# A change to a kernel

A Trainium2 kernel in raw Bass. Each change is traced through the code before it is run; then its result is given, and at the end why.

## The kernel

This version passes the check below. Parts that the changes do not touch are left out, as marked.

~~~python
from contextlib import ExitStack
import concourse.bass as bass
from concourse import mybir
F32 = mybir.dt.float32
BF16 = mybir.dt.bfloat16
I32 = mybir.dt.int32
U32 = mybir.dt.uint32
U8 = mybir.dt.uint8
ALU = mybir.AluOpType
ACT = mybir.ActivationFunctionType
AX = mybir.AxisListType
P = 128
B, S, C = 128, 64, 128
TILES = B * S // P
GROUPS = TILES // 2
GT = 2 * P
# ... lines 17 to 19 left out
H0, D0 = 16, 8
PAIRS = H0 // 2
STRIPS = 4
# ... lines 23 to 26 left out
SLOT = 2 * P
LEAD = 2
FINAL_ROW = 2 * C + 16
X_CHUNKS = 4
def needed(count):
    return not isinstance(count, int) or count > 0
def settle(eng, passed):
    eng.sem_inc(passed, 1)
def within(t, n):
    return not isinstance(t, int) or 0 <= t < n
def rounds(eng, body, n, first=1, last=1, start=0):
    for i in range(start, start + first):
        body(i)
    with eng.Fori(start + first, n - last) as i:
        body(i)
    for i in range(n - last, n):
        body(i)
def opening(nc, A, R):
    n = TILES // X_CHUNKS
    with ExitStack() as ctx:
        sem = lambda name: R.semaphore(nc, "op_" + name)
        R.x_loaded = [sem(f"x{c}") for c in range(X_CHUNKS)]
        w_loaded, made, own_ready, st_done = sem("w_loaded"), sem("made"), sem("own_ready"), sem("st_done")
        spread_ready, bias_done, sharp_made = sem("spread_ready"), sem("bias_done"), sem("sharp_made")
        R.later_loaded = sem("later_loaded")
# ... lines 52 to 56 left out
        first = [(R.w0[n][:, :], A["a0_" + n]) for n in ("wk", "wq", "wv", "wo")]
        first += [(R.bv[:, :], A["a0_bv"]), (R.bq[:, :], A["a0_bq"]), (R.bk[:, :], A["a0_bk"]), (R.pad_i[:, :], A["pad"])]
        first += [(R.bo[:, u, :], A["a0_bo"].partition_broadcast(P)) for u in range(2)]
        later = [(R.w1[n][:, :], A["a1_" + n]) for n in ("wq", "wk", "wv", "wo")]
        for tag, (wr, br) in R.router.items():
            later += [(wr[:, :], A[tag + "_wr"]), (br[:, :], A[tag + "_br"].partition_broadcast(P))]
        R.later = len(later)
        @block.sync
        def _(sp):
            for c in range(X_CHUNKS):
                tiles = slice(c * n, (c + 1) * n)
# ... lines 68 to 80 left out
        def _(pool):
# ... lines 82 to 85 left out
            chained(2, pool.affine_select(out=R.ident[:, :], in_=R.ident[:, :], compare_op=ALU.not_equal, fill=1.0,
                                          base=0, pattern=[[-1, P]], channel_multiplier=1))
# ... lines 88 to 93 left out
            for s in range(STRIPS):
                rows = slice(s * P // STRIPS, (s + 1) * P // STRIPS)
                for c in range(2):
                    first_row = c * P // STRIPS
                    chained(9 + 4 * s + 2 * c, pool.affine_select(
                        out=R.causal[rows, c, :], in_=R.causal[rows, c, :], compare_op=ALU.is_ge, fill=BIG,
                        base=first_row, pattern=[[-1, S]], channel_multiplier=1))
                    chained(10 + 4 * s + 2 * c, pool.affine_select(
                        out=R.pick[rows, c, :], in_=R.pick[rows, c, :], compare_op=ALU.not_equal, fill=1.0,
                        base=first_row, pattern=[[-1, S]], channel_multiplier=1))
            chained(25, pool.iota(R.count[:, :], pattern=[[1, R.count.shape[1]]], base=0, channel_multiplier=0))
            chained(26, pool.memset(R.vx0[:, :, :, :, :, :], 0.0))
            for h in range(2):
                rows = slice(h * S, (h + 1) * S)
# ... lines 108 to 133 left out
class Deviations:
    def __init__(self, nc, ctx, R, tag, first, last):
        sem = lambda name: R.semaphore(nc, f"{tag}_{name}")
        self.R, self.tiles = R, slice(first, last)
        self.half = ctx.enter_context(nc.sbuf_tensor(tag + "_half", [P, last - first], F32))
        self.link, self.var_done, self.sd_done, self.ready = sem("link"), sem("var_done"), sem("sd_done"), sem("rstd_ready")
    def first_half(self, dve):
        R, half, link, t = self.R, self.half, self.link, self.tiles
        mean = lambda k: R.stats[:, t, 3 * k + 1]
        m2 = lambda k: R.stats[:, t, 3 * k + 2]
        dve.tensor_tensor(R.mean[:, t], mean(0), mean(1), ALU.add).then_inc(link, 1)
        dve.tensor_tensor(half[:, :], mean(0), mean(1), ALU.subtract).then_inc(link, 1)
        dve.tensor_tensor(R.rstd[:, t], m2(0), m2(1), ALU.add).then_inc(link, 1)
        dve.wait_ge(link, 3)
        dve.tensor_scalar(R.mean[:, t], R.mean[:, t], 0.5, None, ALU.mult).then_inc(link, 1)
        dve.tensor_tensor(half[:, :], half[:, :], half[:, :], ALU.mult).then_inc(link, 1)
        dve.tensor_scalar(R.rstd[:, t], R.rstd[:, t], 1.0 / C, None, ALU.mult).then_inc(link, 1)
        dve.wait_ge(link, 6)
        dve.scalar_tensor_tensor(R.rstd[:, t], half[:, :], 0.25, R.rstd[:, t], ALU.mult, ALU.add).then_inc(self.var_done, 1)
    def second_half(self, dve):
        R, t = self.R, self.tiles
        dve.wait_ge(self.sd_done, 1)
        dve.reciprocal(R.rstd[:, t], R.rstd[:, t]).then_inc(self.ready, 1)
        dve.wait_ge(self.ready, 1)
    def on_scalar(self, act):
        t = self.tiles
        act.wait_ge(self.var_done, 1)
# ... lines 161 to 172 stand in the diff
    def passes(body, first=0, last=LAST):
        for i in range(first, last + 1):
            body(i // 2, i % 2, i // 2)
    with ExitStack() as ctx:
        sb = lambda name, shape, dt=F32: ctx.enter_context(nc.sbuf_tensor("a0_" + name, shape, dt))
        ps = lambda name, shape: ctx.enter_context(nc.psum_tensor("a0_" + name, shape, F32))
        sem = lambda name: R.semaphore(nc, "a0_" + name)
        x_sb, ident, w = R.x, R.ident, R.w0
        ctxT = sb("ctxT", [P, 2, GT])
        xn, xnT = sb("xn", [P, 2, C]), sb("xnT", [P, GT])
        qx, kx = sb("qx", [P, 2, GT]), sb("kx", [P, 2, PER, GT])
        vx = R.vx0
        mx, rec = sb("mx", [P, 2, H0]), sb("rec", [P, 2, H0])
        pr = sb("pr", [P, 2, H0, S])
        prT = sb("prT", [P, 2, PAIRS, P])
        ao, aoT = sb("ao", [P, 2, H0, D0]), sb("aoT", [P, GT])
        K = Ranks(nc, ctx, A, R, N, max(CHUNKS))
        DEV = Deviations(nc, ctx, R, "n0b", TILES // X_CHUNKS, TILES)
# ... lines 191 to 197 stand in the diff
        ps_o = ps("ps_o", [P, 512])
# ... lines 199 to 205 stand in the diff
        st0_done, slots_done, table_ready = sem("st0_done"), sem("slots_done"), sem("table_ready")
        xn_ready, xb_done, xk_done, xnT_ready, kx_ready = (sem(n) for n in ("xn_ready", "xb_done", "xk_done", "xnT_ready", "kx_ready"))
        qv_done, qv_ready = sem("qv_done"), sem("qv_ready")
        s_done, mx_done, d_ready, p_ready = sem("s_done"), sem("mx_done"), sem("d_ready"), sem("p_ready")
        t_done, t_evac, o_done = sem("t_done"), sem("t_evac"), sem("o_done")
# ... lines 211 to 217 stand in the diff
            def load(G, g):
                if needed(G - 1):
                    sp.wait_ge(qv_done, G - 1)
                sp.dma_start(ctxT[:, g, :], A["ctxT"][:, bass.ds(GT * G, GT)]).then_inc(loaded[g], 16)
            def body(i):
                for g in range(2):
                    load(2 * i + g, g)
            rounds(sp, body, NG // 2, last=0)
            K.load_weights(sp, shared=False)
            sp.wait_ge(R.later_loaded, 16 * R.later)
# ... lines 228 to 230 left out
        def _(pool):
            def bias(G):
                pool.wait_ge(xn_ready, 2 * G + 2)
                settle(pool, passed)
                pool.tensor_tensor(x_sb[:, bass.ds(2 * G, 2), :], x_sb[:, bass.ds(2 * G, 2), :], R.bo[:, :, :], ALU.add).then_inc(xb_done, 1)
            def inverse(D):
                pool.wait_ge(ag_done, D + 1)
                settle(pool, passed)
                pool.tensor_scalar(var[:, :], mv[:, :, 1], EPS, None, ALU.add).then_inc(var_ready, 1)
# ... lines 240 to 251 stand in the diff
            for h in range(2):
                pool.memset(R.vx1[h * S:(h + 1) * S, :, :, P + h], 1.0).then_inc(ones_made, 1)
            pool.wait_ge(ones_made, 4)
            pool.affine_select(out=R.earlier[:, :], in_=R.ones[:, :], compare_op=ALU.is_gt, fill=0.0,
                               base=0, pattern=[[1, P]], channel_multiplier=-1).then_inc(earlier_made, 1)
            pool.wait_ge(earlier_made, 1)
            pool.memset(R.kx1[:, :, :, :], 0.0).then_inc(earlier_made, 1)
            pool.wait_ge(earlier_made, 2)
# ... lines 260 to 263 left out
            def body(p, k, low):
                i = 2 * p + k
                if within(i + 2, NG):
# ... lines 267 to 283 stand in the diff
        @block.vector
        def _(dve):
            def norm(G):
                if needed(G):
                    dve.wait_ge(xk_done, G)
                for u in range(2):
                    dve.tensor_scalar(xn[:, u, :], x_sb[:, 2 * G + u, :], R.mean[:, bass.ds(2 * G + u, 1)], R.rstd[:, bass.ds(2 * G + u, 1)],
                                      ALU.subtract, ALU.mult).then_inc(xn_ready, 1)
            def statistics(g, k):
                dve.wait_ge(x_done, g + 1)
                settle(dve, passed)
                for u in range(2):
                    dve.bn_stats(st[:, 2 * k + u, :], x_sb[:, 2 * g + u, :]).then_inc(st_done, 1)
            def aggregate(D):
                dve.wait_ge(st_done, 4 * D + 4)
                settle(dve, passed)
                for m in range(4):
                    last = dve.bn_aggr(mv[:, m, :], st[:, m, :])
# ... lines 302 to 314 stand in the diff
                return t.rearrange("p (s j) -> p s j", s=STRIPS)
            def peak(i, u):
                dve.tensor_reduce(by_strip(mx[:, u, :]), scores(u), AX.X, ALU.max).then_inc(mx_done, 1)
            def below(i, u):
# ... lines 319 to 322 left out
                dve.tensor_tensor(pr[:, u, :, :].rearrange("p (s j) k -> p s j k", s=STRIPS), scores(u), peaks,
                                  ALU.subtract).then_inc(d_ready, 1)
            def shares(g):
                dve.wait_ge(o_done, g + 1)
                dve.reciprocal(rec[:, :, :], o_cols[:, :, :, D0]).then_inc(rec_done, 1)
                dve.wait_ge(rec_done, g + 1)
                dve.tensor_tensor(ao[:, :, :, :], o_cols[:, :, :, 0:D0],
                                  rec[:, :, :].rearrange("p u (h a) -> p u h a", a=1).broadcast_to([P, 2, H0, D0]),
                                  ALU.mult).then_inc(ao_ready, 1)
            def keep_logits(r):
                dve.wait_ge(l_done, r + 1)
                dve.tensor_tensor(K.logits[:, place(r), :], l_ps.rearrange("p (u e) -> p u e", u=2),
                                  br[:, :].rearrange("p (a e) -> p a e", a=1).broadcast_to([P, 2, E]), ALU.add).then_inc(l_ready, 1)
            def add_output(g):
                dve.wait_ge(y_done, g + 1)
                dve.wait_ge(xb_done, g + 1)
                dve.tensor_tensor(x_sb[:, bass.ds(2 * g, 2), :], y_ps, x_sb[:, bass.ds(2 * g, 2), :], ALU.add).then_inc(x_done, 1)
# ... lines 340 to 342 left out
            for t in range(n, TILES):
                if t % n == 0:
                    dve.wait_ge(R.x_loaded[t // n], 16)
                dve.bn_stats(R.stats[:, t, :], x_sb[:, t, :]).then_inc(st0_done, 1)
            dve.wait_ge(st0_done, TILES - n)
            DEV.first_half(dve)
            K.begin(dve)
            DEV.second_half(dve)
            def body(p, k, low):
# ... lines 352 to 360 stand in the diff
                    statistics(i - 2, k)
                if scored:
                    dve.wait_ge(s_done, i + 1)
                    peak(i, 0)
                if k == 1 and routed:
                    aggregate(p - 1)
                if scored:
# ... lines 368 to 388 stand in the diff
            dve.sem_inc(slots_done, 1)
            dve.wait_ge(table_ready, 1)
            K.keep_slots(dve, ps_s[0:1, 0, 0:2 * P])
        @block.scalar
        def _(act):
            def spread(G, g, heads):
                for j in heads:
                    last = act.activation(kx[:, g, j, :], ps_p[:, GT:2 * GT], ACT.Identity,
# ... lines 397 to 399 left out
            def turned(G):
                act.wait_ge(xk_done, G + 1)
                act.activation(xnT[:, :], ps_p[:, 0:GT], ACT.Copy).then_inc(xnT_ready, 1)
            def qv(G, g):
                act.wait_ge(qv_done, G + 1)
                for e in range(2):
                    rows = slice(e * S, (e + 1) * S)
                    act.activation(vx[rows, g, :, :, e, 0:D0], v_ps[rows], ACT.Copy)
                act.activation(qx[:, g, :], ps_p[:, 0:GT], ACT.Identity, bias=R.bq[:, 0:1]).then_inc(qv_ready, 1)
            def weigh(i, u):
                act.wait_ge(d_ready, 2 * i + u + 1)
                settle(act, passed)
                act.activation(pr[:, u, :, :], pr[:, u, :, :], ACT.Exp, scale=R.sharp[:, bass.ds(2 * i + u, 1)]).then_inc(p_ready, 1)
            def evacuate(i, u):
                for half in range(2):
                    js = slice(4 * half, 4 * half + 4)
                    act.wait_ge(t_done, 4 * i + 2 * u + half + 1)
                    act.activation(prT[:, u, js, :], ps_t[:, js, :], ACT.Copy).then_inc(t_evac, 1)
# ... lines 418 to 421 left out
            def body(p, k, low):
                i = 2 * p + k
                routed = 2 * low + k >= LATE and within(i - LATE, NG)
                if within(i - 1, NG):
                    weigh(i - 1, 1)
                if within(i + 1, NG):
                    turned(i + 1)
                    spread(i + 1, 1 - k, range(0, 1))
                if within(i - 1, NG):
                    evacuate(i - 1, 1)
                if within(i + 1, NG):
# ... lines 433 to 446 stand in the diff
        @block.tensor
        def _(pe):
            def proj_xk(G, g, use):
# ... lines 450 to 455 left out
                pe.matmul(ps_p[:, GT:2 * GT], w["wk"][:, :], ctxT[:, g, :], start=True, stop=True).then_inc(xk_done, 1)
            def proj_qv(G, g):
# ... lines 458 to 463 left out
                pe.matmul(ps_p[:, 0:GT], w["wq"][:, :], xnT[:, :], start=True, stop=True).then_inc(qv_done, 1)
            def scores(i, g):
# ... lines 466 to 468 left out
                at = [(slice(32 * s, 32 * s + 32), slice(b * S, (b + 1) * S), s) for s in range(STRIPS) for b in range(2)]
# ... lines 470 to 481 left out
            def turn(i, u):
                pe.wait_ge(p_ready, 2 * i + u + 1)
                for half in range(2):
                    if u == 0 and half == 0 and needed(i - LATE + 1):
                        pe.wait_ge(rT_ready, i - LATE + 1)
# ... lines 487 to 493 left out
            def weighted(i, u, g):
                if u == 0 and needed(i):
                    pe.wait_ge(x_done, i)
                if u == 0 and needed(i + 1 - LATE):
                    pe.wait_ge(l_ready, i + 1 - LATE)
                for half in range(2):
                    pe.wait_ge(t_evac, 4 * i + 2 * u + half + 1)
                    for b in range(2):
                        for j in range(4 * half, 4 * half + 4):
                            rows = slice(b * S, (b + 1) * S)
                            last = pe.matmul(ps_o[rows, 144 * u + 18 * j:144 * u + 18 * j + 18], prT[:, u, j, rows],
# ... lines 505 to 509 left out
            proj_xk(1, 1, 0)
            def body(p, k, low):
# ... lines 512 to 540 stand in the diff
                if within(i, NG):
                    turn(i, 0)
                if routed:
# ... lines 544 to 549 stand in the diff
                        pe.wait_ge(ao_ready, i)
                    else:
                        pe.wait_ge(x_done, NG)
# ... lines 553 to 558 stand in the diff
                        last = pe.matmul(y_ps[:, u, :], aoT[:, u * P:(u + 1) * P], w["wo"][:, :], start=True, stop=True)
                    last.then_inc(y_done, 1)
                if within(i + 2, NG):
                    proj_xk(i + 2, k, p + 1)
            passes(body)
            pe.wait_ge(slots_done, 1)
            for column in range(2):
                last = pe.matmul(ps_s[0:1, 0, column * P:(column + 1) * P], K.by_partition[:, column:column + 1], ident[:, :], start=True, stop=True)
            last.then_inc(table_ready, 1)
def layer1_attention(nc, A, R, N):
    NG, NB, K = GROUPS, 4, N.top
    AHEAD = 3
    with ExitStack() as ctx:
        sb = lambda name, shape, dt=F32: ctx.enter_context(nc.sbuf_tensor("a1_" + name, shape, dt))
        ps = lambda name, shape: ctx.enter_context(nc.psum_tensor("a1_" + name, shape, F32))
        sem = lambda name: R.semaphore(nc, "a1_" + name)
# ... lines 575 to 577 left out
        comb, mv = sb("comb", [P, 2, 2, 6]), sb("mv", [P, 2, 2, 2])
        log_var, rstd = sb("log_var", [P, 2, 2]), sb("rstd", [P, 2, 2])
# ... lines 580 to 589 left out
        ps_xk, ps_qv, ps_s, ps_t, ps_o, ps_a, ps_y = (ps(n, [P, 512]) for n in ("xk", "qv", "s", "t", "o", "a", "y"))
# ... lines 591 to 596 left out
        hide_ready, passed = sem("hide_ready"), sem("passed")
# ... lines 598 to 604 left out
        def _(sp):
            def body(i):
                for g in range(NB):
                    G = NB * i + g
                    if needed(G - NB + 1):
                        sp.wait_ge(hide_ready, G - NB + 1)
                    if needed(G - NB + 1):
                        sp.wait_ge(qv_done, G - NB + 1)
                    sp.dma_start(ctxT[:, g, :], A["ctxT"][:, bass.ds(GT * G, GT)]).then_inc(loaded[g], 16)
                    sp.dma_start(mask[:, g, :, :], A["mask"].rearrange("(t p) k -> p t k", p=P)[:, bass.ds(2 * G, 2), :]).then_inc(loaded[g], 16)
# ... lines 615 to 626 left out
        def _(dve):
# ... lines 628 to 671 left out
            def body(i):
# ... lines 673 to 727 left out
        def _(act):
# ... lines 729 to 733 left out
            def xk(G, m):
                act.wait_ge(xk_done, G + 1)
                act.activation(xnT[:, :], ps_xk[:, 0:GT], ACT.Copy).then_inc(xnT_ready, 1)
                for h in range(H1):
                    rows = slice(h * D1, (h + 1) * D1)
                    last = act.activation(kx[rows, m, h, :], ps_xk[rows, GT:2 * GT], ACT.Copy)
                last.then_inc(kx_ready, 1)
            def qv(G, g):
                act.wait_ge(qv_done, G + 1)
                act.activation(qT[:, g % 2, :], ps_qv[:, 0:GT], ACT.Copy)
                for h in range(H1):
                    rows = slice(h * S, (h + 1) * S)
                    last = act.activation(vx[rows, g, :, h * D1:(h + 1) * D1],
                                          ps_qv[rows, GT:2 * GT].rearrange("p (b d) -> p b d", b=4), ACT.Copy)
                last.then_inc(qv_ready, 1)
# ... lines 749 to 761 left out
            def body(i):
                for g in range(NB):
                    G, m = NB * i + g, g % 2
                    if within(G, NG):
                        masks(G, g, i)
                    if within(G + 2, NG):
                        deviation(G + 2, m)
                    if within(G - 2, NG):
                        if needed(G - 1):
                            act.wait_ge(aoT_done, G - 1)
                        act.activation(aoT[:, :], ps_a[:, 0:GT], ACT.Copy).then_inc(aoT_ready, 1)
                    if within(G - 1, NG):
                        if needed(G):
                            act.wait_ge(t_done, G)
                        act.activation(prT[:, :, :], ps_t[:, 0:GT].rearrange("p (u q) -> p u q", u=2), ACT.Copy).then_inc(prT_ready, 1)
                    if within(G + 1, NG):
                        qv(G + 1, (g + 1) % NB)
                    if within(G, NG):
                        act.wait_ge(d_ready, G + 1)
                        act.activation(pr[:, m, :, :, :], pr[:, m, :, :, :], ACT.Exp, scale=D1 ** -0.5).then_inc(p_ready, 1)
                    if within(G + 2, NG):
                        xk(G + 2, m)
# ... lines 784 to 786 left out
        def _(pe):
# ... lines 788 to 810 left out
            def body(i):
                for g in range(NB):
# ... lines 813 to 847 left out
                    if within(G - 1, NG):
# ... lines 849 to 852 left out
                        for u in range(2):
                            for b in range(2):
                                rows = slice(b * S, (b + 1) * S)
# ... lines 856 to 861 left out
def end_phase(nc, R):
    numbers = sorted(s.num for s in R.semaphores)
    first = 0
    for n in range(1, len(numbers) + 1):
        if n == len(numbers) or numbers[n] != numbers[n - 1] + 1:
            R.stale.append(range(numbers[first], numbers[n - 1] + 1))
            first = n
    for s in R.semaphores:
        nc.release_semaphore(s)
    R.semaphores = []
# ... lines 872 to 875 left out
    R.stale = []
class Routing:
    REGION = B * S + SLOT
    def __init__(self, nc, ctx, tag, experts, top, width, final=False):
        sb = lambda name, shape, dt=F32: ctx.enter_context(nc.sbuf_tensor(f"{tag}_{name}", shape, dt))
        self.tag, self.experts, self.top, self.width = tag, experts, top, width
        self.slots = TILES * P * top // SLOT + experts
        self.final, self.row = final, FINAL_ROW if final else C
        self.spare = experts * self.REGION if final else 0
        rows = experts * self.REGION + (SLOT if final else 0)
# ... lines 886 to 895 left out
        self.pos_i = sb("pos_i", [P, top, TILES], I32)
        self.shift = sb("shift", [P, experts])
        self.slot_e = sb("slot_e", [P, LEAD + self.slots], I32)
        self.slot_row = sb("slot_row", [P, self.slots], I32)
class Ranks:
    def __init__(self, nc, ctx, A, R, N, most):
        sb = lambda name, shape, dt=F32: ctx.enter_context(nc.sbuf_tensor(f"{N.tag}r_{name}", shape, dt))
# ... lines 903 to 909 stand in the diff
        self.chosen = sb("chosen", [P, most, E], BF16)
        self.e_f = sb("e_f", [P, E])
        self.start, self.base = sb("start", [P, E]), sb("base", [P, E])
        self.rank, self.prod = sb("rank", [P, most, E]), sb("prod", [P, most, E])
        self.cnt_i, self.tail = sb("cnt_i", [P, E], I32), sb("tail", [P, E], I32)
        self.need, self.ends, self.ends2 = (sb(n, [P, E]) for n in ("need", "ends", "ends2"))
# ... lines 916 to 920 left out
        self.ew_loaded, self.ws_loaded, self.link, self.kept = sem("ew_loaded"), sem("ws_loaded"), sem("link"), sem("kept")
        self.chosen_ready, self.ranked, self.read, self.routed = (sem(n) for n in ("chosen_ready", "ranked", "read", "routed"))
        self.sent, self.tail_ready, self.cleared = sem("sent"), sem("tail_ready"), sem("cleared")
    def load_weights(self, sp, shared):
        A, N, tag = self.A, self.N, self.N.tag
        WE = A[tag + "_w"].shape[2]
        loads = 0
        if shared:
            sp.dma_start(N.ws[:, 0:2 * FF], A[tag + "_ws"]).then_inc(self.ws_loaded, 16)
            sp.dma_start(N.ws[:, 2 * FF:], A[tag + "_wsd"]).then_inc(self.ws_loaded, 16)
        for e in range(N.experts):
            sp.dma_start(N.w[:, e, 0:WE], A[tag + "_w"][e]).then_inc(self.ew_loaded, 16)
# ... lines 933 to 937 left out
    def clear_tails(self, sp, blank):
        N = self.N
# ... lines 940 to 944 left out
        for first in range(0, N.experts, 4):
            rows = self.nc.values_load_multi_w_load_instructions(
# ... lines 947 to 952 left out
        N = self.N
# ... lines 954 to 959 left out
    def rank_matmuls(self, pe, rank_ps, c, n):
        pe.wait_ge(self.chosen_ready, c + 1)
        E, chosen = self.N.experts, self.chosen
        pe.matmul(rank_ps[:, 0:n, :], self.R.earlier[:, :], chosen[:, 0:n, :], start=True, stop=False, skip_group_check=True)
        for t in range(n):
            last = pe.matmul(rank_ps[:, t + 1:n + 1, :], self.R.ones[:, :], chosen[:, t:t + 1, :].broadcast_to([P, n - t, E]),
                             start=False, stop=(t == n - 1), skip_group_check=True)
        last.then_inc(self.ranked, 1)
    def step(self, dve, *instructions):
        for x in instructions:
            x.then_inc(self.link, 1)
        self.links += len(instructions)
        dve.wait_ge(self.link, self.links)
    def over_tiles(self, t, n):
        return t.rearrange("p (a e) -> p a e", a=1).broadcast_to([P, n, self.N.experts])
    def begin(self, dve):
        step, R, N, E = self.step, self.R, self.N, self.N.experts
# ... lines 977 to 980 left out
    def best_of(self, dve, first, places):
        tiles = list(enumerate(range(places.start, places.stop)))
        self.step(dve, *[dve.max(self.N.best[:, first + u, :], self.logits[:, t, :]) for u, t in tiles])
        self.step(dve, *[dve.max_index(self.index[:, t, :], self.N.best[:, first + u, :], self.logits[:, t, :]) for u, t in tiles])
    def choose(self, dve, first, n):
        step, N, tiles = self.step, self.N, slice(first, first + n)
        step(dve, dve.tensor_copy(self.index_f[:, 0:n, :], self.index[:, 0:n, 0:N.top]))
        step(dve, *[dve.tensor_tensor(N.hit[:, k, tiles, :], self.over_tiles(self.e_f[:, :], n),
                                      self.index_f[:, 0:n, k:k + 1].broadcast_to([P, n, N.experts]), ALU.is_equal) for k in range(N.top)])
        if N.top == 2:
# ... lines 991 to 1007 stand in the diff
        base, start, need, shift, cnt_i = self.base, self.start, self.need, self.shift, self.cnt_i
        dve.tensor_copy(self.tail[:, :], base[:, :]).then_inc(self.tail_ready, 1)
        step(dve.tensor_tensor(need[:, :], base[:, :], start[:, :], ALU.subtract))
        step(dve.tensor_scalar(cnt_i[:, :], need[:, :], float(SLOT - 1), None, ALU.add))
        step(dve.tensor_scalar(cnt_i[:, :], cnt_i[:, :], SLOT.bit_length() - 1, None, ALU.arith_shift_right))
        step(dve.tensor_copy(need[:, :], cnt_i[:, :]))
        step(dve.tensor_copy(self.ends[:, :], need[:, :]))
# ... lines 1015 to 1021 left out
    def slot_experts(self, dve):
        N, E = self.N, self.N.experts
        step = lambda *instructions: self.step(dve, *instructions)
# ... lines 1025 to 1031 left out
    def slot_rows(self, dve):
        N, E = self.N, self.N.experts
        step = lambda *instructions: self.step(dve, *instructions)
# ... lines 1035 to 1042 left out
    def slots_by_partition(self, dve):
        N, E, pair = self.N, self.N.experts, self.by_partition
        step = lambda *instructions: self.step(dve, *instructions)
# ... lines 1046 to 1054 left out
        N = self.N
        dve.tensor_copy(N.slot_e[0:1, LEAD:], turned[:, 0:N.slots])
        dve.tensor_copy(N.slot_row[0:1, :], turned[:, P:P + N.slots])
def route_and_share(nc, A, R, N):
    E = N.experts
    STEPS, FOUR, CHUNK, RING = TILES // 4, 4 * P, 16, 9
# ... lines 1061 to 1063 left out
    with ExitStack() as ctx:
        sb = lambda name, shape, dt=F32: ctx.enter_context(nc.sbuf_tensor(f"f1r_{name}", shape, dt))
        ps = lambda name, shape: ctx.enter_context(nc.psum_tensor(f"f1r_{name}", shape, F32))
        sem = lambda name: R.semaphore(nc, f"f1r_{name}")
        wr, br = R.router["f1"]
        K = Ranks(nc, ctx, A, R, N, CHUNK)
        D = Deviations(nc, ctx, R, "n3", 0, TILES)
        rows = K.xn_all
# ... lines 1072 to 1077 left out
        rank_ps = ps_r[:, 0:(CHUNK + 1) * E].rearrange("p (t e) -> p t e", e=E)
        made, blank_ready, ids_ready, away_ready = sem("made"), sem("blank_ready"), sem("ids_ready"), sem("away_ready")
        xn_ready, xT_done, xT_ready = sem("xn_ready"), sem("xT_done"), sem("xT_ready")
        l_done, l_ready = sem("l_done"), sem("l_ready")
# ... lines 1082 to 1125 left out
        def _(dve):
# ... lines 1127 to 1132 left out
            for G in range(GROUPS + 1):
                m = G % 2
                if G < STEPS:
                    dve.wait_ge(l_done, G + 1)
                    at = 4 * G % CHUNK
# ... lines 1138 to 1163 left out
        def _(pe):
# ... lines 1165 to 1178 left out
            def gate_and_up(G):
                m, at = G % 2, G % 2 * GT
# ... lines 1181 to 1210 left out
def experts(nc, A, R, N, gated, out=None):
    tag, NS = N.tag, N.slots
# ... lines 1213 to 1217 left out
    with ExitStack() as ctx:
        sb = lambda name, shape, dt=F32: ctx.enter_context(nc.sbuf_tensor(f"{tag}e_{name}", shape, dt))
        ps = lambda name, shape: ctx.enter_context(nc.psum_tensor(f"{tag}e_{name}", shape, F32))
        sem = lambda name: R.semaphore(nc, f"{tag}e_{name}")
        NB = 8 if N.final else 4
        x = sb("x", [P, NB, T, N.row])
        xT = sb("xT", [P, 2, SLOT])
        w = sb("w", [P, NB, W])
        hg = sb("hg", [P, HALVES, SLOT])
        hT = sb("hT", [P, 2, HALVES, SLOT])
# ... lines 1228 to 1233 stand in the diff
        STORES = T if N.final else 1
        ps_x, ps_y = [ps(f"ps_x{i}", [P, 512]) for i in range(2)], [ps(f"ps_y{i}", [P, 512]) for i in range(2)]
        ps_h = [ps(f"ps_h{i}", [P, H // P, SLOT]) for i in range(2)]
# ... lines 1237 to 1240 left out
        block = ctx.enter_context(nc.Block(no_gpsimd_drain=True))
# ... lines 1242 to 1244 left out
        def _(sp):
            def body(i):
                rows = table(N.slot_row[0:1, bass.ds(NB * i, NB)], NB, mybir.EngineType.SP, N.last_row)
                for n in range(NB):
                    J = NB * i + n
                    if needed(J - NB + 1):
                        sp.wait_ge(y_ready if N.final else xT_done, J - NB + 1)
                    sp.dma_start(x[:, n, :, :], N.rows_in[bass.ds(rows[n], SLOT), :].rearrange("(p u) c -> p u c", p=P)).then_inc(loaded[n], 16)
            rounds(sp, body, NS // NB, last=0)
# ... lines 1254 to 1260 stand in the diff
                    if N.final:
                        for u in range(T):
                            pool.indirect_dma_start(rows_of_out, bass.IndirectOffsetOnAxis(ap=ids[:, n, u:u + 1], axis=0), y[:, n, u, :], None,
# ... lines 1264 to 1274 stand in the diff
        def _(dve):
            def weights(J, n, e):
                if needed(J - NB + 1):
# ... lines 1278 to 1280 left out
                dve.tensor_copy(w[:, n, :], N.w[:, bass.ds(e, 1), :].rearrange("p a c -> p (a c)")).then_inc(w_ready, 1)
            def body(i):
                ahead = min(NB, NS - NB * i - LEAD) if isinstance(i, int) else NB
                if ahead > 0:
                    e = table(N.slot_e[0:1, bass.ds(NB * i + 2 * LEAD, ahead)], ahead, mybir.EngineType.DVE, N.experts - 1)
                for n in range(NB):
                    J, m = NB * i + n, n % 2
                    if gated and within(J, NS):
                        dve.wait_ge(g_ready, J + 1)
                        if needed(J - 1):
                            dve.wait_ge(y_done, J - 1)
                        dve.tensor_tensor(hT[:, m, :, :], ps_h[m][:, 0:HALVES, :], hg[:, :, :], ALU.mult).then_inc(h_ready, 1)
                    if within(J - 1, NS):
                        l = (n - 1) % NB
                        if needed(J):
                            dve.wait_ge(y_done, J)
                        if needed(16 * STORES * (i if n else i - 1)):
                            dve.wait_ge(stored[l], 16 * STORES * (i if n else i - 1))
                        results = ps_y[1 - m][:, 0:SLOT].rearrange("p (u c) -> p u c", c=C)
                        if N.final:
                            dve.tensor_copy(ids[:, l, :], x[:, l, :, 2 * C])
                            dve.tensor_tensor(y[:, l, :, :], results, x[:, l, :, C:2 * C], ALU.add).then_inc(y_ready, 1)
                        else:
                            bias = w[:, l, B2:B2 + C].rearrange("p (a c) -> p a c", a=1).broadcast_to([P, T, C])
                            dve.tensor_tensor(y[:, l, :, :], results, bias, ALU.add).then_inc(y_ready, 1)
                    if within(J + LEAD, NS):
                        weights(J + LEAD, (n + LEAD) % NB, e[n])
            first = table(N.slot_e[0:1, LEAD:2 * LEAD], LEAD, mybir.EngineType.DVE, N.experts - 1)
# ... lines 1309 to 1321 left out
        def _(act):
# ... lines 1323 to 1328 left out
            def body(i):
                for n in range(NB):
                    J, m = NB * i + n, n % 2
                    if within(J + 1, NS):
                        turned(J + 1, 1 - m)
                    act.wait_ge(h_done, J + 1)
                    if gated:
                        if needed(J):
                            act.wait_ge(h_ready, J)
                        act.activation(hg[:, :, :], ps_h[m][:, HALVES:2 * HALVES, :], ACT.Silu).then_inc(g_ready, 1)
                    else:
                        if needed(J - 1):
                            act.wait_ge(y_done, J - 1)
                        for j in range(HALVES):
                            last = act.activation(hT[:, m, j, :], ps_h[m][:, j, :], ACT.Gelu, bias=w[:, n, B1 + j:B1 + j + 1])
                        last.then_inc(h_ready, 1)
            rounds(act, body, NS // NB)
        @block.tensor
        def _(pe):
# ... lines 1348 to 1356 left out
            def body(i):
                for n in range(NB):
                    J, m = NB * i + n, n % 2
                    if within(J + 1, NS):
                        turn(J + 1, (n + 1) % NB, i + (n + 1) // NB)
                    if within(J, NS):
                        pe.wait_ge(xT_ready, J + 1)
                        pe.wait_ge(w_ready, J + 1)
                        if needed(J - 1):
                            pe.wait_ge(h_ready, J - 1)
                        for j in range(H // P):
                            last = pe.matmul(ps_h[m][:, j, :], w[:, n, j * P:(j + 1) * P], xT[:, m, :], start=True, stop=True)
                        last.then_inc(h_done, 1)
                    if within(J - 1, NS):
                        l = (n - 1) % NB
                        if needed(J):
                            pe.wait_ge(h_ready, J)
                        if needed(J - 2):
                            pe.wait_ge(y_ready, J - 2)
                        for u in range(T):
                            for j in range(HALVES):
                                last = pe.matmul(ps_y[1 - m][:, u * P:(u + 1) * P], hT[:, 1 - m, j, u * P:(u + 1) * P],
                                                 w[:, l, H + j * C:H + (j + 1) * C], start=(j == 0), stop=(j == HALVES - 1))
                        last.then_inc(y_done, 1)
# ... lines 1381 to 1384 left out
        sb = lambda name, shape, dt=F32: ctx.enter_context(nc.sbuf_tensor(name, shape, dt))
        self.semaphores, self.stale = [], []
        self.x = sb("x_sb", [P, TILES, C])
        self.stats = sb("stats", [P, TILES, 6])
        self.mean, self.rstd = sb("mean", [P, TILES]), sb("rstd", [P, TILES])
        self.ident = sb("ident", [P, P])
# ... lines 1391 to 1440 left out
def program(nc, A, out):
    with ExitStack() as ctx:
        R = Resident(nc, ctx, A)
# ... lines 1444 to 1452 stand in the diff
        with ExitStack() as layer:
            N = Routing(nc, layer, "f1", E1, 1, 2 * FF + HALVES * C, final=True)
            route_and_share(nc, A, R, N)
            experts(nc, A, R, N, gated=True, out=out)
        end_phase(nc, R)
# ... lines 1458 to 1461 left out
def kernel(**inputs):
# ... lines 1463 to 1466 left out
    A = {n[3:]: nc.dram_tensor(n, a.shape, mybir.dt.from_np(a.dtype), kind="ExternalInput").ap() for n, a in arrays.items()}
# ... lines 1468 to 1471 left out
~~~

## The check

Each version is built for the chip and then run in the instruction-level simulator with its race detector on. The run must end, and the outputs must be finite and agree with the reference within bounds. A version can fail by a data race, a semaphore race, a deadlock, NaN or inf, wrong values, a read of memory that it has not written, or a refusal by the build. The simulator fills memory that was never written with NaN and refuses most reads of bytes that still belong to an earlier tile. The race detector takes semaphore waits and drains, with what follows from them, as order. Queue order serves between TensorE's matmuls and transposes, except in the row-tile case below; on another engine it does not order a compute instruction's write after an earlier compute instruction's read, whatever the distance. It also counts as data races, when nothing orders them, two engines on one PSUM bank and 32-partition quadrant, reads included; two matmuls from different row tiles of one tiling mode into one bank and quadrant; and two Pool instructions in which different Q7 cores both read or both write the same 16 partitions, the cores being counted from each operand's start partition. A wait on an engine's compute instruction covers its earlier compute instructions. Most reads of SBUF or PSUM bytes last written under another tensor's name are refused, padding included.

## Change 1, to the kernel above

~~~diff
--- before.py
+++ after.py
@@ -161,12 +161,13 @@
         act.activation(self.R.rstd[:, t], self.R.rstd[:, t], ACT.Sqrt, bias=self.R.eps[:, 0:1]).then_inc(self.sd_done, 1)
 def layer0_attention(nc, A, R, N):
     NT, NG, E = TILES, GROUPS, N.experts
-    CHUNKS = [8] * 7 + [4, 4]
+    CHUNKS = [8] * 6 + [4] * 4
     FIRST = [sum(CHUNKS[:c]) for c in range(len(CHUNKS) + 1)]
     LATE = 3
     CHOOSES = {FIRST[c + 1] // 2 - 1 + LATE: c for c in range(len(CHUNKS))}
-    RANKS = {i + 2: c for i, c in CHOOSES.items()}
-    LAST = NG + LATE + 1
+    RANKED = [i + 2 if i < NG else i + 1 for i in CHOOSES]
+    PLACES = [i + 1 if i <= NG else i for i in RANKED]
+    LAST = NG + LATE
     assert FIRST[-1] == NT
     def place(G):
         return slice(2 * G - max(f for f in FIRST if f <= 2 * G), 2 * G + 2 - max(f for f in FIRST if f <= 2 * G))
@@ -191,7 +192,7 @@
         (wr, br) = R.router["f0"]
         st, mv = sb("st", [P, 4, 6]), sb("mv", [P, 4, 2])
         var, rstd = sb("var", [P, 4]), sb("rstd", [P, 4])
-        xn2, xnT2 = sb("xn2", [P, 2, C]), sb("xnT2", [P, GT])
+        xnT2 = sb("xnT2", [P, GT])
         ps_s = ps("ps_s", [P, STRIPS, 512])
         ps_t = ps("ps_t", [P, PAIRS, P])
         ps_p = ps("ps_p", [P, 512])
@@ -199,7 +200,8 @@
         o_cols = ps_o[:, 0:2 * H0 * (D0 + 1)].rearrange("p (u h c) -> p u h c", u=2, c=D0 + 1)
         l_ps = ps_o[:, 2 * H0 * (D0 + 1):2 * H0 * (D0 + 1) + 2 * E]
         y_ps = ps_o[:, 0:GT].rearrange("p (u c) -> p u c", u=2)
-        rank_ps = ps_t[:, PAIRS // 2:, :].rearrange("p j q -> p (j q)")[:, 0:(max(CHUNKS) + 1) * E].rearrange("p (t e) -> p t e", e=E)
+        first_rank = 2 * H0 * (D0 + 1) + 2 * E
+        rank_ps = ps_o[:, first_rank:first_rank + (max(CHUNKS) + 1) * E].rearrange("p (t e) -> p t e", e=E)
         v_ps = ps_p[:, GT:2 * GT].rearrange("p (b j d) -> p b j d", b=4, d=D0)
         loaded = [sem(f"loaded{g}") for g in range(2)]
         passed, ones_made, earlier_made, zeros_made = sem("passed"), sem("ones_made"), sem("earlier_made"), sem("zeros_made")
@@ -211,7 +213,7 @@
         rec_done, ao_ready, aoT_done, aoT_ready = sem("rec_done"), sem("ao_ready"), sem("aoT_done"), sem("aoT_ready")
         y_done, x_done = sem("y_done"), sem("x_done")
         st_done, ag_done, var_ready, rstd_ready = sem("st_done"), sem("ag_done"), sem("var_ready"), sem("rstd_ready")
-        xn2_ready, x2_done, rT_done, rT_ready, l_done, l_ready = (sem(n) for n in ("xn2_ready", "x2_done", "rT_done", "rT_ready", "l_done", "l_ready"))
+        rT_done, rT_ready, l_done, l_ready = (sem(n) for n in ("rT_done", "rT_ready", "l_done", "l_ready"))
         block = ctx.enter_context(nc.Block(no_gpsimd_drain=True))
         @block.sync
         def _(sp):
@@ -240,12 +242,6 @@
                 pool.wait_ge(var_ready, D + 1)
                 settle(pool, passed)
                 pool.tensor_tensor(rstd[:, :], var[:, :], R.minus_half[:, :], ALU.pow).then_inc(rstd_ready, 1)
-            def second(r):
-                t = bass.ds(2 * r, 2)
-                pool.wait_ge(xn2_ready, 2 * r + 2)
-                settle(pool, passed)
-                pool.tensor_tensor(x_sb[:, t, :], x_sb[:, t, :], xn2[:, :, :], ALU.add).then_inc(x2_done, 1)
-                pool.tensor_copy(K.xn_all[:, t, :], xn2[:, :, :]).then_inc(K.kept, 1)
             pool.memset(R.vx1[:, :, :, :], 0.0).then_inc(ones_made, 1)
             pool.memset(R.ones[:, :], 1.0).then_inc(ones_made, 1)
             pool.wait_ge(ones_made, 2)
@@ -267,17 +263,15 @@
                     bias(i + 2)
                 if k == 1 and low >= 1 and within(i - LATE, NG):
                     inverse(p - 1)
-                if 2 * low + k >= LATE and within(i - LATE, NG):
-                    second(i - LATE)
             MOST, sent = 3, 0
             for i in range(LAST + 2):
-                if i <= LAST:
-                    body(i // 2, i % 2, i // 2)
-                ranked = [FIRST[c + 1] for at, c in RANKS.items() if at < i]
-                tiles = min(MOST, max(ranked, default=0) - sent)
+                placed = [FIRST[c + 1] for c in range(len(CHUNKS)) if PLACES[c] < i]
+                tiles = min(MOST, max(placed, default=0) - sent)
                 for t in range(sent, sent + tiles):
                     K.send(pool, max(c for c in range(len(CHUNKS)) if FIRST[c] <= t), t, t + 1)
                 sent += tiles
+                if i <= LAST:
+                    body(i // 2, i % 2, i // 2)
             for t in range(sent, TILES):
                 K.send(pool, max(c for c in range(len(CHUNKS)) if FIRST[c] <= t), t, t + 1)
             pool.wait_ge(K.sent, 16 * TILES * N.top)
@@ -302,13 +296,11 @@
                 last.then_inc(ag_done, 1)
             def second_norm(r, D, k):
                 dve.wait_ge(rstd_ready, D + 1)
-                if needed(r):
-                    dve.wait_ge(rT_done, r)
-                    dve.wait_ge(K.kept, r)
                 for u in range(2):
                     m = 2 * (1 - k) + u
-                    dve.tensor_scalar(xn2[:, u, :], x_sb[:, 2 * r + u, :], mv[:, m, 0:1], rstd[:, m:m + 1],
-                                      ALU.subtract, ALU.mult).then_inc(xn2_ready, 1)
+                    last = dve.tensor_scalar(K.xn_all[:, 2 * r + u, :], x_sb[:, 2 * r + u, :], mv[:, m, 0:1], rstd[:, m:m + 1],
+                                             ALU.subtract, ALU.mult)
+                last.then_inc(K.kept, 1)
             def scores(u):
                 return ps_s[:, :, u * PER * S:(u + 1) * PER * S].rearrange("p s (j k) -> p s j k", j=PER)
             def by_strip(t):
@@ -352,9 +344,6 @@
                 i = 2 * p + k
                 scored, added = within(i, NG), within(i - 1, NG)
                 routed = 2 * low + k >= LATE and within(i - LATE, NG)
-                if LATE < i <= NG + LATE:
-                    dve.wait_ge(l_ready, i - LATE)
-                    K.best_of(dve, 2 * (i - LATE - 1), place(i - LATE - 1))
                 if within(i + 2, NG):
                     norm(i + 2)
                 if within(i - 2, NG):
@@ -368,21 +357,29 @@
                     below(i, 0)
                 if routed:
                     second_norm(i - LATE, p - 2 + k, k)
-                if isinstance(i, int) and i in RANKS:
-                    c = RANKS[i]
-                    K.positions(dve, rank_ps, c, FIRST[c], CHUNKS[c])
                 if added:
                     shares(i - 1)
                 if scored:
                     peak(i, 1)
                     below(i, 1)
+                if LATE < i <= NG + LATE:
+                    dve.wait_ge(l_ready, i - LATE)
+                    K.best_of(dve, 2 * (i - LATE - 1), place(i - LATE - 1))
+                if i - 1 in CHOOSES:
+                    c = CHOOSES[i - 1]
+                    K.choose(dve, FIRST[c], CHUNKS[c])
+                for c in range(len(CHUNKS)):
+                    if PLACES[c] == i != RANKED[c]:
+                        K.places(dve, c, FIRST[c], CHUNKS[c])
                 if added:
                     add_output(i - 1)
                 if routed:
                     keep_logits(i - LATE)
-                if i - 1 in CHOOSES:
-                    c = CHOOSES[i - 1]
-                    K.choose(dve, FIRST[c], CHUNKS[c])
+                for c in range(len(CHUNKS)):
+                    if RANKED[c] == i:
+                        K.read_ranks(dve, rank_ps, c, CHUNKS[c])
+                    if PLACES[c] == i == RANKED[c]:
+                        K.places(dve, c, FIRST[c], CHUNKS[c])
             passes(body)
             K.starts(dve)
             K.slots_by_partition(dve)
@@ -433,14 +430,14 @@
                     spread(i + 1, 1 - k, range(1, PER))
                 if within(i, NG):
                     weigh(i, 0)
-                if within(i + 1, NG):
-                    qv(i + 1, 1 - k)
                 if routed:
                     act.wait_ge(rT_done, i - LATE + 1)
                     act.activation(xnT2[:, :], ps_t[:, 0:2, :].rearrange("p v q -> p (v q)"), ACT.Copy).then_inc(rT_ready, 1)
                 if within(i - 1, NG):
                     act.wait_ge(aoT_done, i)
                     act.activation(aoT[:, :], ps_t[:, 4:6, :].rearrange("p v q -> p (v q)"), ACT.Copy).then_inc(aoT_ready, 1)
+                if within(i + 1, NG):
+                    qv(i + 1, 1 - k)
                 if within(i, NG):
                     evacuate(i, 0)
             passes(body)
@@ -512,29 +509,27 @@
                 i = 2 * p + k
                 r = i - LATE
                 routed = 2 * low + k >= LATE and within(r, NG)
-                ranks = isinstance(i, int) and i in RANKS
                 if within(i, NG):
                     scores(i, k)
+                if i - 1 in RANKED and not within(i - 1, NG):
+                    pe.wait_ge(K.read, RANKED.index(i - 1) + 1)
                 if within(i - 1, NG):
                     turn(i - 1, 1)
+                    if i - 1 in RANKED:
+                        pe.wait_ge(K.read, RANKED.index(i - 1) + 1)
                     weighted(i - 1, 0, 1 - k)
+                    if i in RANKED:
+                        K.rank_matmuls(pe, rank_ps, RANKED.index(i), CHUNKS[RANKED.index(i)])
                     weighted(i - 1, 1, 1 - k)
                 if within(i + 1, NG):
                     proj_qv(i + 1, 1 - k)
-                if ranks:
-                    if RANKS[i] == 0:
-                        pe.wait_ge(earlier_made, 1)
-                        pe.wait_ge(R.later_loaded, 16 * R.later)
-                    K.rank_matmuls(pe, rank_ps, RANKS[i], CHUNKS[RANKS[i]])
                 if routed:
-                    pe.wait_ge(xn2_ready, 2 * r + 2)
+                    pe.wait_ge(K.kept, r + 1)
                     for v in range(2):
-                        last = pe.transpose(ps_t[:, v, :], xn2[:, v, :], ident[:, :])
+                        last = pe.transpose(ps_t[:, v, :], K.xn_all[:, 2 * r + v, :], ident[:, :])
                     last.then_inc(rT_done, 1)
                 if within(i - 1, NG):
                     pe.wait_ge(ao_ready, i)
-                    if ranks:
-                        pe.wait_ge(K.read, RANKS[i] + 1)
                     for u in range(2):
                         last = pe.transpose(ps_t[:, 4 + u, :], ao[:, u, :, :].rearrange("p h d -> p (h d)"), ident[:, :])
                     last.then_inc(aoT_done, 1)
@@ -544,6 +539,7 @@
                     pe.wait_ge(rT_ready, r + 1)
                     if r == 0:
                         pe.wait_ge(R.later_loaded, 16 * R.later)
+                        pe.wait_ge(earlier_made, 1)
                     if needed(r):
                         pe.wait_ge(l_ready, r)
                     if within(i - 1, NG):
@@ -553,6 +549,9 @@
                     for v in range(2):
                         last = pe.matmul(l_ps[:, v * E:(v + 1) * E], xnT2[:, v * P:(v + 1) * P], wr[:, :], start=True, stop=True)
                     last.then_inc(l_done, 1)
+                if i in RANKED and not within(i - 1, NG):
+                    pe.wait_ge(l_ready, min(r + 1, NG))
+                    K.rank_matmuls(pe, rank_ps, RANKED.index(i), CHUNKS[RANKED.index(i)])
                 if within(i - 1, NG):
                     pe.wait_ge(aoT_ready, i)
                     for u in range(2):
@@ -903,7 +902,7 @@
         sem = lambda name: R.semaphore(nc, f"{N.tag}r_{name}")
         E, K = N.experts, N.top
         self.nc, self.A, self.R, self.N, self.links = nc, A, R, N, 0
-        self.xn_all = sb("xn_all", [P, TILES, N.row])
+        self.xn_all = sb("xn_all", [P, TILES, N.row]) if N.final else N.xn_all
         self.logits = sb("logits", [P, most, E])
         self.index = sb("index", [P, most, 8], U32)
         self.index_f = sb("index_f", [P, most, K])
@@ -991,17 +990,21 @@
             dve.tensor_tensor(self.chosen[:, 0:n, :], N.hit[:, 0, tiles, :], N.hit[:, 1, tiles, :], ALU.add).then_inc(self.chosen_ready, 1)
         else:
             dve.tensor_copy(self.chosen[:, 0:n, :], N.hit[:, 0, tiles, :]).then_inc(self.chosen_ready, 1)
-    def positions(self, dve, rank_ps, c, first, n):
+    def read_ranks(self, dve, rank_ps, c, n):
+        dve.wait_ge(self.ranked, c + 1)
+        self.step(dve, dve.tensor_tensor(self.rank[:, 0:n, :], rank_ps[:, 0:n, :], self.over_tiles(self.base[:, :], n), ALU.add))
+        self.step(dve, dve.tensor_tensor(self.base[:, :], rank_ps[:, n, :], self.base[:, :], ALU.add))
+        dve.sem_inc(self.read, 1)
+    def places(self, dve, c, first, n):
         step, N, tiles = self.step, self.N, slice(first, first + n)
-        dve.wait_ge(self.ranked, c + 1)
-        step(dve, dve.tensor_tensor(self.rank[:, 0:n, :], rank_ps[:, 0:n, :], self.over_tiles(self.base[:, :], n), ALU.add))
-        step(dve, dve.tensor_tensor(self.base[:, :], rank_ps[:, n, :], self.base[:, :], ALU.add))
-        dve.sem_inc(self.read, 1)
         for k in range(N.top):
             step(dve, dve.tensor_tensor(self.prod[:, 0:n, :], N.hit[:, k, tiles, :], self.rank[:, 0:n, :], ALU.mult))
             step(dve, dve.tensor_reduce(N.pos[:, k, tiles], self.prod[:, 0:n, :], AX.X, ALU.add))
             step(dve, dve.tensor_copy(N.pos_i[:, k, tiles], N.pos[:, k, tiles]))
         dve.sem_inc(self.routed, 1)
+    def positions(self, dve, rank_ps, c, first, n):
+        self.read_ranks(dve, rank_ps, c, n)
+        self.places(dve, c, first, n)
     def starts(self, dve):
         E = self.N.experts
         step = lambda *instructions: self.step(dve, *instructions)
@@ -1228,6 +1231,7 @@
         y = sb("y", [P, NB, T, C])
         if not N.final:
             prod, moved, place_link = sb("prod", [P, TILES, N.experts]), sb("moved", [P, TILES]), sem("place_link")
+            x2_done = sem("x2_done")
         if N.final:
             ids = sb("ids", [P, NB, T], I32)
             rows_of_out = out.rearrange("p t c -> (p t) c")
@@ -1254,7 +1258,7 @@
         @block.gpsimd
         def _(pool):
             clear_stale(pool, R)
-            def body(i):
+            def body(i, summed):
                 for n in range(NB):
                     J = NB * i + n
                     pool.wait_ge(y_ready, J + 1)
@@ -1264,11 +1268,19 @@
                                                     bounds_check=B * S - 1, oob_is_err=False).then_inc(stored[n], 16)
                     else:
                         pool.dma_start(N.rows_out[bass.ds(SLOT * J, SLOT), :].rearrange("(p u) c -> p u c", p=P), y[:, n, :, :]).then_inc(stored[n], 16)
+                        if summed and n % 2 == 1:
+                            t = bass.ds(NB * i + n - 1, 2)
+                            pool.tensor_tensor(R.x[:, t, :], R.x[:, t, :], N.xn_all[:, t, :], ALU.add).then_inc(x2_done, 1)
             if N.final:
                 for i in range(NS // NB):
-                    body(i)
+                    body(i, False)
             else:
-                rounds(pool, body, NS // NB)
+                SUMS = TILES // NB
+                body(0, True)
+                with pool.Fori(1, SUMS) as i:
+                    body(i, True)
+                with pool.Fori(SUMS, NS // NB) as i:
+                    body(i, False)
             for n in range(NB):
                 pool.wait_ge(stored[n], 16 * STORES * (NS // NB))
         @block.vector
@@ -1444,9 +1456,11 @@
         opening(nc, A, R)
         with ExitStack() as layer:
             N = Routing(nc, layer, "f0", E0, 2, FF + HALVES * C + HALVES + C)
-            layer0_attention(nc, A, R, N)
-            end_phase(nc, R)
-            experts(nc, A, R, N, gated=False)
+            with ExitStack() as rows:
+                N.xn_all = rows.enter_context(nc.sbuf_tensor("f0_xn_all", [P, TILES, C], F32))
+                layer0_attention(nc, A, R, N)
+                end_phase(nc, R)
+                experts(nc, A, R, N, gated=False)
             end_phase(nc, R)
             layer1_attention(nc, A, R, N)
         end_phase(nc, R)
~~~

### Trace

1. Hunks in order.
- `CHUNKS` = six 8s and four 4s; `RANKED`, `PLACES` replace `RANKS`; `LAST` = NG + LATE.
- `xn2` removed; `rank_ps` moves from `ps_t` to `ps_o`; semaphores `xn2_ready`, `x2_done` removed.
- Pool: `second` removed; sends follow `PLACES` and come before `body`.
- DVE: `second_norm` writes `K.xn_all`, increments `K.kept`; `best_of` and `choose` move; `positions` splits into `read_ranks` and `places`.
- ACT: `qv` moves after the `aoT` copy.
- PE: rank matmuls go between the two `weighted` calls, or after the logits in the tail; transposes read `K.xn_all`.
- `xn_all` of layer 0 lives across `experts`, where Pool adds it into `R.x` (`x2_done`).

2. Numbers. TILES = 64, NG = 32, LAST = 35. FIRST = 0, 8, …, 48, 52, 56, 60, 64. CHOOSES keys = FIRST[c+1]//2 + 2 = 6, 10, 14, 18, 22, 26, 28, 30, 32, 34. RANKED = 8, 12, 16, 20, 24, 28, 30, 32, 33, 35. PLACES = 9, 13, 17, 21, 25, 29, 31, 33, 33, 35. `choose` runs in passes 7, 11, …, 27, 29, 31, 33, 35, after the `best_of` of group i−4: group 3 in pass 7, group 31 in pass 35. All fit within LAST.

3. Layout of `ps_o`, one bank. `o_cols` 0:288, `l_ps` 288:288+2E, `rank_ps` 9E columns after, `y_ps` 0:256. This needs 11E ≤ 224; the value of E0 is left out.

4. Does the rank group spoil an accumulation? The Trainium skill, PSUM — Partial Sum Buffer, states that a start clears the bank's written-bits, not its data. The first rank matmul (`start=True`) writes rows 0:n; `t = 0` adds to rows 1:n and overwrites row n, whose bit is clear. The group is contiguous in PE's queue. The flags of the `weighted` matmul are left out; each call writes its own columns `144 * u + 18 * j`, and data of u = 0 stays.

5. Rank writes against DVE on the `ps_o` bank, pass 8. `weighted(7, 0)` waits `x_done` ≥ 7 (`add_output(6)`, pass 7) and `l_ready` ≥ 5 (`keep_logits(4)`, last `ps_o` read of pass 7). The next DVE read, `shares(7)`, waits `o_done` ≥ 8; one count per group, so it comes from u = 1, with the incrementing line left out. The rank matmuls lie inside that window. `chosen_ready` ≥ 1 comes from pass 7, so the wait is met.

6. `read_ranks` in pass 8 against PE writes. It follows `add_output(7)` (`y_done` ≥ 8), and the y matmul is PE's last `ps_o` write of pass 8; `proj_xk` writes `ps_p`. In pass 9, `pe.wait_ge(K.read, RANKED.index(i - 1) + 1)` stands before `weighted(8, 0)`. `K.read` is a `sem_inc`, but it follows `step`'s `dve.wait_ge(self.link, …)` on both reads, so it signals completion.

7. Tail. Pass 32: rank of chunk 7 between `weighted(31, ·)`, chosen in pass 31. Pass 33: PE waits `K.read` ≥ 8 first, then logits r = 30 (`l_ready` ≥ 30, `x_done` ≥ 32), then `l_ready` ≥ min(31, 32) and `chosen_ready` ≥ 9. DVE pass 33: `second_norm(30)`, `best_of(29)`, `choose(8)`, `places(7)`, `keep_logits(30)` giving 31, `read_ranks(8)`, `places(8)`. `places(7)` reads `rank` through `step` waits before `read_ranks(8)` rewrites it. No cycle. Pass 34: `K.read` ≥ 9 precedes logits 31. Pass 35: `l_ready` ≥ 32, `chosen_ready` ≥ 10. `routed` counts in chunk order and ends at 10.

8. Is `chosen` rewritten while PE reads it? `choose(6)` in pass 29 follows `read_ranks(5)` of pass 28, which waited `ranked` ≥ 6. `choose(8)` follows `read_ranks(7)`. Ordered. `earlier_made` is now awaited in pass 3, ahead of pass 8.

9. `K.logits` after moving `best_of`. In pass 7 `best_of(3)` reads places 6:8 and `keep_logits(4)` writes 0:2. In pass 31 group 27 sits at 2:4, group 28 at 0:2. Each `best_of` ends in a `link` wait before any later write. `index` is read by `choose` in the pass of the chunk's last `best_of`, also under `step`.

10. `second_norm`. Each tile of `xn_all` is written once, so the dropped waits on `rT_done` and `K.kept` guarded only `xn2`. PE waits `K.kept` ≥ r + 1, one increment per group, as with the removed Pool copy; `send`'s body is left out. `aggregate(D+1)` rewrites `mv` after a `st_done` wait on later DVE instructions, covering the reads. Pool's `rstd` rewrite waits `ag_done`, later than those reads as well.

11. Removed `pe.wait_ge(K.read)` before the `ao` transposes guarded `rank_ps` in `ps_t`, now gone. The removed rank block also carried `chosen_ready`.

12. Moved `qv`. ACT pass i now waits `rT_done`, `aoT_done` ≥ i, then `qv_done` ≥ i + 2; PE issues `proj_qv(i+1)` before both transposes. What did the earlier `qv` imply for PE? `proj_xk(i+2)` overwrites `ps_p`, which `qv(i+1)` reads. Before, `pe.wait_ge(aoT_ready, i)` covered `qv`, as it preceded the `aoT` copy on ACT. Now `qv(i+1)` comes after that copy. PE's waits on ACT in pass i: `turn(i, 0)` waits `p_ready` (`weigh(i, 0)`, before `qv`), `rT_ready`, `aoT_ready`, all on instructions ahead of `qv`. `t_evac` of `evacuate(i, 0)` is awaited only in pass i + 1. Through DVE nothing later reaches PE in that pass. So the order must come from `proj_xk` itself, lines 450 to 455, left out. `qv_ready` has a count G for `qv(G−1)`, and passes 0's `proj_xk(2)` and the prologue's `proj_xk(1, 1, 0)` have no `aoT_ready` wait before them in the passing code, so some other line orders them; which one is not printed. The step stays open.

13. Pool sends before `body`. In iteration 10, tiles 0 to 2 need `routed` ≥ 1, DVE pass 9, which needs `rstd_ready` from `inverse(3)` and `xb_done`, issued in earlier iterations. No cycle.

14. Sums in `experts`. NB = 4, SUMS = 16; n = 1, 3 give tiles 4i:4i+2 and 4i+2:4i+4, so i = 0…15 covers 0:64 once each. NS = 64 + E0, so the second `Fori` runs from 16 to 16 + E0/4. Operands are SBUF fp32, all from partition 0, disjoint tiles, legal for GpSimd. `xn_all` is fully written under `f0_xn_all` by groups 0…31. Do `experts` lines for layer 0 read `R.x`? None printed; the combine in layer 1 comes later.

15. Who waits on `x2_done`? No printed line. The block has `no_gpsimd_drain=True` and ends with `pool.wait_ge(stored[n], …)`, DMA completions only. `R.x` is read in layer 1, and `f0_xn_all` is freed before `layer1_attention` allocates. `second` was followed by a `K.kept` increment on a later Pool instruction; the new add has no such follower among printed lines. Lines 1309 to 1321 and the block's exit behaviour are left out, and the diff adds no wait. On the printed lines the last add, tiles 62:64, is ordered before neither layer 1's access to `R.x` nor the reuse of `xn_all`'s bytes, unless the block's closing barrier covers it. `clear_stale` later clears `x2_done` with no wait on it either.

16. Weighing. Steps 4 to 11, 13 and 14 close. Two places stay open: step 12 depends on unprinted waits, and step 15 shows Pool writes with an increment nobody awaits, in a block that skips the GpSimd drain, while layer 0's Pool code waits out its own writes (`earlier_made`). Step 15 is the likelier report, as unordered accesses to `R.x` or the freed bytes; a semaphore report on `x2_done` is second. Forecast: a data race.

Verdict before the run: it fails with a data race (chance of passing: 40 in 100).

### Result

The version failed with a data race.

~~~text
RaceCondition: Single-core race (core 0)
WRITE(a1_ctxT) without proper synchronization with prior op READ(f0_xn_all) which is Pool instruction #259, but this WRITE is only synchronized with Pool instructions through #232. The current op is SDMA packets on HWDGE queue of SP (qSPDynamicHW) engines 0,1,2,3,4,5,6,7,8,9,10,11,12,13,14,15 (#172 on engine 0).
Prior Instruction I-8024 :  PL TensorTensor out=[dt.float32@x_sb_set:R[Pool_tmp_8029][[8192, 128], [1, 256]]] in=[dt.float32@x_sb_set:R[Pool_tmp_8029][[8192, 128], [1, 256]], dt.float32@f0_xn_all_set:R[Pool_tmp_8031][[8192, 128], [1, 256]]] op=AluOpType.add  update:S[f0e_x2_done]++1
Current Instruction I-8733 :  SP DMACopy out=[dt.float32@a1_ctxT_set:[[1024, 128], [1, 256]]] in=[dt.float32@in_ctxT_set:[[8192, 128], [1, 256]]] queue=qSPDynamicHW mode=Copy oob_is_err=True cce_op=AluOpType.bypass single_packet=False ant_dge_precooked=True  update:S[a1_loaded0]+=16
~~~

## Trying a fix

Step 15 found it: Pool #259, the add that reads `f0_xn_all` and increments `f0e_x2_done`, is unawaited, while SP's `a1_ctxT` load is synchronized only through Pool #232. Pool must await all 32 increments before `experts` ends, covering both the reused bytes and `R.x`.

~~~diff
--- before.py
+++ after.py
@@ -1282,4 +1282,5 @@
                 with pool.Fori(SUMS, NS // NB) as i:
                     body(i, False)
+                pool.wait_ge(x2_done, GROUPS)
             for n in range(NB):
                 pool.wait_ge(stored[n], 16 * STORES * (NS // NB))
~~~

`SUMS` is 16 and each summed body increments `x2_done` twice, so the wait for `GROUPS` = 32 is met exactly and cannot hang. Pool passes it before leaving the block, as it already does for `stored`, so layer 1 follows every add. The message came in layer 1, so layer 0 seems clean. The remaining risk is a fault further on in layer 1 or the final phase that this one hid. Chance of passing: 88 in 100.

The patched version passed the check.

The run confirms that one wait at the full count, 16 trips × 2 adds = 32, ends the reported race and that no fault behind it fails the check; the patched version was not run on a chip. The patch cures the fault and keeps every hunk of the change. It gives up only the overlap of Pool's unfinished adds with what follows the block. The wait could as well stand after the `stored` waits. That the other engines follow Pool's wait rests on the synchronization at the block's end, which is not printed; the passing run bears it out.

## Why change 1 failed

The rule is the check's: off TensorE, only semaphore waits and drains, with what follows from them, order an engine's accesses. The Trainium skill, PSUM — Partial Sum Buffer, agrees that a sequencer-only instruction waits for dispatch of earlier instructions, not for completion. In the passing kernel the add in `second` was followed by a Pool copy incrementing `K.kept`, which `second_norm` awaited; what covered the last group there is not printed.

On a chip the Pool loop still runs from `SUMS` to `NS // NB` after the last add, so actual damage is unsettled (not run).

The trace in hindsight. Step 15 decided it, and it holds. The message settles that step's reservation: the block's closing barrier does not cover the add, and the freed bytes, not `R.x`, are reported first. Step 12's open question, the moved `qv` against `proj_xk`, brought no report: that code stands unchanged in the patched version, which passes, so left-out lines likely order it. The possible semaphore report on `x2_done` was not met. Steps 3, 4, 5, 10, 12 and 15 rested on left-out lines: the value of E0, the `weighted` flags, the `o_done` increment, `send`, the waits of `proj_xk`, the block's exit.

To carry over. When a change adds Pool compute to a block with `no_gpsimd_drain=True`, check that a wait on its completion, or on a later Pool compute instruction's, at a count that covers the last of it, or an explicit Pool drain behind it, is ordered before anything that conflicts with its reads or writes, also where a tensor it reads is freed and the next phase reuses the bytes. A wait before the block ends is one way.
